# A change to a kernel

A Trainium2 kernel in raw Bass. Each change is traced through the code before it is run; then its result is given, and at the end why.

## The inputs

The reference program's inputs, by name, type and shape:

~~~text
L0_attn_x: float32 [8, 512, 128]
L0_attn_Wq: float32 [128, 128]
L0_attn_Wk: float32 [128, 128]
L0_attn_Wv: float32 [128, 128]
L0_ffn_Wqkv: float32 [6, 128, 3072]
L0_ffn_q_scale: float32 [6, 64]
L0_ffn_k_scale: float32 [6, 64]
L0_ffn_Wo: float32 [6, 1024, 128]
L0_ffn_ln_g: float32 [6, 128]
L0_ffn_ln_b: float32 [6, 128]
L0_ffn_W1: float32 [6, 128, 682]
L0_ffn_b1: float32 [6, 682]
L0_ffn_W2: float32 [6, 341, 128]
L0_ffn_b2: float32 [6, 128]
~~~

## The kernel

This version passes the check below. Parts that the changes do not touch are left out, as marked.

~~~python
from contextlib import ExitStack
import numpy as np
import concourse.bass as bass
from concourse import mybir
F32 = mybir.dt.float32
BF16 = mybir.dt.bfloat16
I32 = mybir.dt.int32
ALU = mybir.AluOpType
ACT = mybir.ActivationFunctionType
AX = mybir.AxisListType
P = 128
B, N, C = 8, 512, 128
T = N // P
EPS = 1e-5
GH, GD = 16, 8
# ... lines 16 to 21 stand in the diff
    def __init__(self, sem, per):
        self.sem, self.per = sem, per
    def at(self, batch, n):
        assert 1 <= n <= self.per
        return batch * self.per + self.per + n
    def before(self, batch):
        return batch * self.per + self.per
def rsqrt(eng, y, x, t, steps, batch, n):
    eng.tensor_scalar(y.bitcast(I32), x.bitcast(I32), -0.5, RSQRT_MAGIC, ALU.mult, ALU.add).then_inc(steps.sem, 1)
    for i in range(3):
        eng.wait_ge(steps.sem, steps.at(batch, n + 3 * i + 1))
        eng.tensor_tensor(t, y, y, ALU.mult).then_inc(steps.sem, 1)
        eng.wait_ge(steps.sem, steps.at(batch, n + 3 * i + 2))
        eng.scalar_tensor_tensor(t, t, -0.5, x, ALU.mult, ALU.mult).then_inc(steps.sem, 1)
        eng.wait_ge(steps.sem, steps.at(batch, n + 3 * i + 3))
        eng.scalar_tensor_tensor(y, t, 1.5, y, ALU.add, ALU.mult).then_inc(steps.sem, 1)
    eng.wait_ge(steps.sem, steps.at(batch, n + RSQRT_LINKS))
RSQRT_LINKS = 10
NORM_LINKS = RSQRT_LINKS + 2
def layernorm_part(nc, x_dram, ident_dram, X):
    with ExitStack() as ctx:
        sb = lambda n, s, d=F32: ctx.enter_context(nc.sbuf_tensor(n, s, d))
        sem = lambda n: ctx.enter_context(nc.semaphore(n))
        xt = sb("ln_xt", [P, B * T, C])
        xn = sb("ln_xn", [P, B * T, C])
        ident = sb("ln_ident", [P, P])
        stats = sb("ln_stats", [P, B * T, 6])
        mv = sb("ln_mv", [P, B * T, 2])
        var = sb("ln_var", [P, B * T])
        rstd = sb("ln_rstd", [P, B * T])
        tmp = sb("ln_tmp", [P, B * T])
        tr = ctx.enter_context(nc.psum_tensor("ln_tr", [P, 2, 512], F32))
# ... lines 54 to 58 left out
        def _(sp):
            sp.dma_start(xt[:], x_dram.rearrange("b (t p) c -> p (b t) c", p=P)).then_inc(loaded, 16)
            sp.dma_start(ident[:], ident_dram).then_inc(ident_loaded, 16)
        @block.vector
        def _(dve):
            dve.sem_inc(chain.sem, chain.per)
            dve.wait_ge(loaded, 16)
            for i in range(B * T):
                last = dve.bn_stats(stats[:, i, :], xt[:, i, :])
            last.then_inc(chain.sem, 1)
            dve.wait_ge(chain.sem, chain.at(0, 1))
            for i in range(B * T):
                last = dve.bn_aggr(mv[:, i, :], stats[:, i, :])
            last.then_inc(chain.sem, 1)
            dve.wait_ge(chain.sem, chain.at(0, 2))
            dve.tensor_scalar(var[:], mv[:, :, 1], EPS, None, ALU.add).then_inc(chain.sem, 1)
            dve.wait_ge(chain.sem, chain.at(0, 3))
            rsqrt(dve, rstd[:], var[:], tmp[:], chain, 0, 3)
            for i in range(B * T):
                dve.tensor_scalar(xn[:, i, :], xt[:, i, :], mv[:, i, 0:1], rstd[:, i:i + 1],
                                  ALU.subtract, ALU.mult).then_inc(normed, 1)
        @block.tensor
        def _(pe):
            pe.wait_ge(ident_loaded, 16)
            for b in range(B):
# ... lines 84 to 86 left out
                for t in range(T):
                    last = pe.transpose(tr[:, b % 2, t * P:(t + 1) * P], xn[:, b * T + t, :], ident[:])
                last.then_inc(transposed, 1)
        @block.scalar
        def _(act):
            for b in range(B):
                act.wait_ge(transposed, b + 1)
                act.copy(X[:, b, 1:1 + N], tr[:, b % 2, :]).then_inc(copied, 1)
        @block.gpsimd
        def _(pool):
            pool.memset(X[:, :, 0:1], 0.0)
def global_attention_part(nc, x_dram, w_dram, rope_dram, ident_dram, X, sum_dram, parts_dram, maxes_dram):
    with ExitStack() as ctx:
        sb = lambda n, s, d=F32: ctx.enter_context(nc.sbuf_tensor(n, s, d))
        ps = lambda n, s, d=F32: ctx.enter_context(nc.psum_tensor(n, s, d))
        sem = lambda n: ctx.enter_context(nc.semaphore(n))
        signal = lambda n, per: Signal(sem(n), per)
        w = sb("ga_w", [P, 5, P])
        rope = sb("ga_rope", [P, 2, N])
        ident = sb("ga_ident", [P, P])
        xa = sb("ga_xa", [P, N])
# ... lines 108 to 116 stand in the diff
        pt = sb("ga_pt", [P, 8, 2, N])
        os = sb("ga_os", [P, 2, N])
# ... lines 119 to 127 stand in the diff
        prod_done = signal("ga_prod_done", 4)
        v_ready = signal("ga_v_ready", 1)
        full_ready = signal("ga_full_ready", 6)
        parts_ready = signal("ga_parts_ready", 6)
        parts_out = [signal(f"ga_{n}_parts_out", 16) for n in "qk"]
        stacked = signal("ga_stacked", 16 * 4 * len(TERMS))
        s_ready = signal("ga_s_ready", 64)
        max_done = signal("ga_max_done", 64)
# ... lines 136 to 142 stand in the diff
        os_ready = signal("ga_os_ready", 4)
        ot_ready = signal("ga_ot_ready", 4)
        out_steps = signal("ga_out_steps", 8)
        x_loaded = signal("ga_x_loaded", 16)
        y_ready = signal("ga_y_ready", 1)
        stored = signal("ga_stored", 16)
# ... lines 149 to 255 stand in the diff
                dve.sem_inc(s.sem, s.per)
# ... lines 257 to 341 stand in the diff
INNER = LH * LD
WIN = 32
NW = N // WIN
SPAN = 2 * WIN
HID = C * 4 * 2 // 3
CHUNKS = tuple((k, min(P, HID - k)) for k in range(0, HID, P))
NC_ = len(CHUNKS)
MASKED = -1e30
TINY = 1e-24
V_G, V_BLN, V_B1, V_B2, NVEC = 0, 1, 2, 2 + 2 * NC_, 3 + 2 * NC_
UNITS = 4
def layers_part(nc, X, d):
    with ExitStack() as ctx:
        sb = lambda n, s, dt=F32: ctx.enter_context(nc.sbuf_tensor(n, s, dt))
        ps = lambda n, s, dt=F32: ctx.enter_context(nc.psum_tensor(n, s, dt))
        sem = lambda n: ctx.enter_context(nc.semaphore("ly_" + n))
        signal = lambda n, per: Signal(sem(n), per)
        wqk = sb("ly_wqk", [P, UNITS, 4, P])
        mvo = sb("ly_mvo", [P, LH, P])
        wv_raw = sb("ly_wv", [P, LH // 2, P])
        wo_raw = sb("ly_wo", [P, LH // 2, P])
# ... lines 363 to 367 left out
        ident = sb("ly_ident", [P, P])
        ones = sb("ly_ones", [P, P])
        heads = sb("ly_heads", [P, 32])
# ... lines 371 to 375 left out
        prod = sb("ly_prod", [P, 8, N])
# ... lines 377 to 390 left out
        pt = sb("ly_pt", [P, NW, LH // 2, WIN])
# ... lines 392 to 399 left out
        pj_ps = ps("ly_pj_ps", [P, 2, N])
        nr_ps = ps("ly_nr_ps", [P, N])
        st_ps = ps("ly_st_ps", [P, 2, 512])
        ta_ps = ps("ly_ta_ps", [P, 2, 512])
        to_ps = ps("ly_to_ps", [P, 512])
        consts, init = sem("consts"), sem("init")
# ... lines 406 to 412 left out
        proj_ready = signal("proj_ready", 16)
        sq_done = signal("sq_done", 16)
        prod_done = signal("prod_done", 32)
# ... lines 416 to 424 left out
        s_ready = signal("s_ready", 4)
# ... lines 426 to 454 left out
        def layers(eng, body, new_layer=lambda layer: None, old_layer=lambda layer: None):
            last = LAYERS - 1
            def middle(layer):
                with eng.Fori(2, B) as b:
                    n = layer * B + b
                    body((n, b), (n - 1, b - 1), (n - 2, b - 2, layer), None)
            new_layer(0)
            body((0, 0), None, None, 0)
            body((1, 1), (0, 0), None, None)
            with eng.Fori(0, last) as layer:
                middle(layer)
                n = layer * B + B
                new_layer(layer + 1)
                body((n, 0), (n - 1, B - 1), (n - 2, B - 2, layer), layer + 1)
                body((n + 1, 1), (n, 0), (n - 1, B - 1, layer), None)
# ... lines 470 to 478 left out
        def _(sp):
            for s in (core_loaded, raw_loaded, tail_loaded, kbd_loaded, qp_loaded):
                sp.sem_inc(s.sem, s.per)
# ... lines 482 to 493 left out
            for dst, src in ((tables, d["rot"]), (ident, d["ident"]), (heads, d["heads"]), (pick, d["pick"]), (ones, d["ones"]),
                             (mask, d["mask"]), (identb, d["identb"])):
                sp.dma_start(dst[:], src).then_inc(consts, 16)
            load_raw(0)
            load_tail(0)
            sp.wait_ge(init, 2)
            def new_layer(layer):
                if isinstance(layer, int) and layer == 0:
                    return
                sp.wait_ge(proj_ready.sem, proj_ready.at(layer * B - 1, proj_ready.per))
                load_core(layer)
                load_raw(layer)
            def old_layer(layer):
                sp.wait_ge(x2_done.sem, x2_done.before(layer * B + B))
                load_tail(layer + 1)
            def body(core, tail, ffn, fresh):
                if core is None:
                    return
                n, _ = core
                for g in range(UNITS):
                    sp.wait_ge(rot_done.sem, rot_done.at(n, 4 * g + 2))
                    for p in range(2):
                        for half in range(2):
                            sp.dma_start(qp[64 * half:64 * half + 64, g % 2, p], qr[64 * p:64 * p + 64, half]).then_inc(qp_loaded.sem, 16)
                    sp.wait_ge(kn_done.sem, kn_done.at(n, 2 * g + 2))
                    for p in range(2):
                        for z in range(2):
                            for half in range(2):
                                src, dst = 64 * p + 32 * z, 64 * half + 32 * z
                                sp.dma_start(kbd[dst:dst + 32, p, z, WIN:], kn[src:src + 32, half]).then_inc(kbd_loaded.sem, 16)
            layers(sp, body, new_layer, old_layer)
        @block.tensor
        def _(pe):
            for s in (mvo_ready, proj_ready, ns_ready, ss_ready, r_ready, s_ready, t_ready, xtr_ready, u_ready,
                      att_ready, mean_ready, var_ready, rb_ready, h_ready, ffn_ready):
                pe.sem_inc(s.sem, s.per)
            pe.wait_ge(consts, 16 * 7)
            def new_layer(layer):
                pe.wait_ge(core_loaded.sem, core_loaded.at(layer, core_loaded.per))
            def body(core, tail, ffn, fresh):
                n, place = core or (None, None)
                m, tail_place = tail or (None, None)
                q, ffn_place, layer = ffn or (None, None, None)
                def project(g, *tiles):
                    if g == 0:
                        pe.wait_ge(xs_ready.sem, xs_ready.at(n, 2))
                    for i in tiles:
                        k = 4 * g + i - 2
                        if k < 0:
                            pe.wait_ge(prod_done.sem, prod_done.before(n))
# ... lines 544 to 548 left out
                def square_sums(g):
# ... lines 550 to 554 left out
                    for i in range(4):
                        last = pe.matmul(nr_ps[32 * i:32 * i + 32, :], heads[:], sq[:, i, :], start=True, stop=True)
                    last.then_inc(ns_ready.sem, 1)
                def sums_by_token(g):
                    pe.wait_ge(ns_copied.sem, ns_copied.at(n, g + 1))
                    for t in range(T):
                        last = pe.matmul(nr_ps[:, 8 * t:8 * t + 8], nsum[:, t * P:(t + 1) * P], pick[:], start=True, stop=True)
                    last.then_inc(ss_ready.sem, 1)
                def spread_norms(g):
                    pe.wait_ge(rn_steps.sem, rn_steps.at(n, (g + 1) * NORM_LINKS))
                    for t in range(T):
                        last = pe.transpose(nr_ps[:, t * P:(t + 1) * P],
                                            rnx[:, t].rearrange("p h d -> p (h d)"), ident[:])
                    last.then_inc(r_ready.sem, 1)
                def scores(g, n=n):
# ... lines 570 to 579 left out
                    for t in range(T):
                        for p in range(2):
                            for c in range(4):
                                w, at = 4 * t + c, 256 * (t % 2) + 128 * p
                                last = pe.matmul(st_ps[32 * c:32 * c + 32, t // 2, at:at + 128], qp[:, g % 2, p, WIN * w:WIN * w + WIN],
                                                 kbd[:, p, :, WIN * w:WIN * w + SPAN], start=False, stop=True, skip_group_check=True)
                    last.then_inc(s_ready.sem, 1)
                def token_transposes(r):
# ... lines 588 to 591 left out
                    for i in range(8):
                        w = 8 * r + i
                        for z in range(2):
                            last = pe.matmul(st_ps[64 * z:64 * z + SPAN, i // 4, (i % 4) * P:(i % 4 + 1) * P],
                                             xs[:, WIN * w:WIN * w + SPAN], ident[:], start=True, stop=True)
                    last.then_inc(xtr_ready.sem, 1)
                def prob_transposes(g, n=n):
# ... lines 599 to 605 left out
                    for hp in range(2):
                        for t in range(T):
                            last = pe.transpose(st_ps[:, hp, t * P:(t + 1) * P], sx[:, g % 2, t, 2 * hp:2 * hp + 2, :], ident[:])
# ... lines 609 to 747 left out
                def products(g, *tiles):
                    for i in tiles:
                        dve.wait_ge(sq_done.sem, sq_done.at(n, 4 * g + i + 1))
                        for table, k in unit_tables(i):
                            if g == 0:
                                dve.wait_ge(rot_done.sem, rot_done.before(n))
                            elif i % 2 == 0:
                                dve.wait_ge(rot_done.sem, rot_done.at(n, 4 * (g - 1) + i + 2))
                            dve.tensor_tensor(prod[:, k, :], pj_ps[:, i % 2, :], rot[:, table, :], ALU.mult).then_inc(prod_done.sem, 1)
# ... lines 757 to 850 left out
        def _(act):
# ... lines 852 to 855 left out
            def body(core, tail, ffn, fresh):
# ... lines 857 to 887 left out
                def exponentials(g, n=n):
                    act.wait_ge(s_less.sem, s_less.at(n, g + 1))
                    act.activation(sx[:, g % 2], sx[:, g % 2], ACT.Exp).then_inc(p_exp.sem, 1)
# ... lines 891 to 965 left out
        def _(pool):
            for s in (rot_done, s_less, p_ready):
                pool.sem_inc(s.sem, s.per)
            def body(core, tail, ffn, fresh):
                n, place = core or (None, None)
                m, tail_place = tail or (None, None)
                q, ffn_place, layer = ffn or (None, None, None)
                def rotate(g, *tiles):
                    for i in tiles:
                        pool.wait_ge(prod_done.sem, prod_done.at(n, 8 * g + 4 * (i // 2) + 4))
                        if i < 2:
                            if g >= 2:
                                pool.wait_ge(s_ready.sem, s_ready.at(n, g - 1))
                            elif tail is not None:
                                pool.wait_ge(s_ready.sem, s_ready.at(m, g + 3))
                            dst = qr[:, i, :]
                            if g == 0:
                                pool.wait_ge(qp_loaded.sem, qp_loaded.before(n))
                            else:
                                pool.wait_ge(qp_loaded.sem, qp_loaded.at(n, 16 * 4 * g))
                        else:
                            if g == 0:
                                pool.wait_ge(kn_done.sem, kn_done.before(n))
                            else:
                                pool.wait_ge(kn_done.sem, kn_done.at(n, 2 * g))
                            dst = kr[:, i % 2, :]
                        k = 2 * i
                        pool.tensor_tensor(dst, prod[:, k, :], prod[:, k + 1, :], ALU.add if i % 2 else ALU.subtract).then_inc(rot_done.sem, 1)
                def less_max(g, n=n):
                    pool.wait_ge(s_max.sem, s_max.at(n, g + 1))
                    pool.tensor_tensor(sx[:, g % 2], sx[:, g % 2], smax[:, g % 2].unsqueeze(3).to_broadcast([P, T, 4, SPAN]),
                                       ALU.subtract).then_inc(s_less.sem, 1)
                def normal_probs(g, n=n):
                    pool.wait_ge(p_sum.sem, p_sum.at(n, 2 * g + 2))
                    pool.tensor_tensor(sx[:, g % 2], sx[:, g % 2], rsum[:, g % 2].unsqueeze(3).to_broadcast([P, T, 4, SPAN]),
                                       ALU.mult).then_inc(p_ready.sem, 1)
                C_, T_, F_ = core is not None, tail is not None, ffn is not None
                if C_: rotate(0, 0, 1)
                if T_: normal_probs(2, m)
                if C_: rotate(0, 2, 3)
                if T_: less_max(3, m)
                if C_: rotate(1, 0, 1)
                if T_: normal_probs(3, m)
                if C_: rotate(1, 2, 3); less_max(0); rotate(2, 0, 1); normal_probs(0); rotate(2, 2, 3)
                if C_: less_max(1); rotate(3, 0, 1); normal_probs(1); rotate(3, 2, 3); less_max(2)
            layers(pool, body)
def final_part(nc, sum_dram, ident_dram, X, out_dram):
    with ExitStack() as ctx:
        sb = lambda n, s: ctx.enter_context(nc.sbuf_tensor(n, s, F32))
        sem = lambda n: ctx.enter_context(nc.semaphore(n))
        part = sb("fi_part", [P, B * T, C])
        res = sb("fi_res", [P, B * T, C])
        ident = sb("fi_ident", [P, P])
        xt = sb("fi_xt", [P, 2, N])
        tr = ctx.enter_context(nc.psum_tensor("fi_tr", [P, 2, 512], F32))
        loaded, copied, transposed, added, stored = (sem("fi_" + n) for n in ("loaded", "copied", "transposed", "added", "stored"))
# ... lines 1022 to 1024 left out
        def _(sp):
            sp.dma_start(part[:], rows(sum_dram)).then_inc(loaded, 16)
            sp.dma_start(ident[:], ident_dram).then_inc(loaded, 16)
            for b in range(B):
                sp.wait_ge(added, b + 1)
                sp.dma_start(rows(out_dram)[:, b * T:(b + 1) * T], res[:, b * T:(b + 1) * T]).then_inc(stored, 16)
            sp.wait_ge(stored, 16 * B)
        @block.scalar
        def _(act):
            for b in range(B):
                if b >= 2:
                    act.wait_ge(transposed, b - 1)
                act.copy(xt[:, b % 2, :], X[:, b, 1:1 + N]).then_inc(copied, 1)
        @block.tensor
        def _(pe):
            pe.wait_ge(loaded, 32)
            for b in range(B):
# ... lines 1042 to 1044 left out
                for t in range(T):
                    last = pe.transpose(tr[:, b % 2, t * P:(t + 1) * P], xt[:, b % 2, t * P:(t + 1) * P], ident[:])
                last.then_inc(transposed, 1)
        @block.vector
        def _(dve):
            dve.wait_ge(loaded, 32)
            for b in range(B):
                dve.wait_ge(transposed, b + 1)
                dve.tensor_tensor(res[:, b * T:(b + 1) * T].rearrange("p t c -> p (t c)"), tr[:, b % 2, :],
                                  part[:, b * T:(b + 1) * T].rearrange("p t c -> p (t c)"), ALU.add).then_inc(added, 1)
def program(nc, a):
    with nc.sbuf_tensor("x_all", [P, B, 1 + N], F32) as X:
        layernorm_part(nc, a["x"], a["ident"], X)
        global_attention_part(nc, a["x"], a["ga_w"], a["ga_rope"], a["ident"], X, a["sum"], a["ga_parts"], a["ga_maxes"])
        layers_part(nc, X, a)
        final_part(nc, a["sum"], a["ident"], X, a["out"])
def rope_tables():
    f = np.float32
    inv = np.power(f(10000.0), (f(-2.0) * np.arange(GD // 2, dtype=f) / f(GD)).astype(f)).astype(f)
    ang = np.arange(N, dtype=f)[:, None] * inv[None]
    cos, sin = (np.tile(np.repeat(g(ang), 2, axis=-1).T, (GH, 1)) for g in (np.cos, np.sin))
    sign = np.where(np.arange(P) % 2 == 0, -1, 1).astype(f)
    return np.ascontiguousarray(np.stack([cos, sin * sign[:, None]], axis=1).astype(f))
def rotation_tables():
# ... lines 1069 to 1072 left out
    scale = np.power(((half + f(0.4 * LD)) / f(1.4 * LD))[None], ((t - N // 2) / f(WIN // 2))[:, None]).astype(f)
    four = [f(8.0) * np.cos(ang) * scale, f(8.0) * np.sin(ang) * scale, np.cos(ang) / scale, np.sin(ang) / scale]
    return np.ascontiguousarray(np.stack([np.tile(a.T, (4, 1)) for a in four], axis=1).astype(f))
def score_mask():
# ... lines 1077 to 1079 left out
    first = (np.arange(P)[:, None] >= WIN) | (k[None] >= WIN)
    m = np.zeros((P, T, 4, SPAN), np.float32)
    m[:] = np.where(seen, 0, MASKED)[:, None, None]
    m[:, 0] = np.where(seen & first, 0, MASKED)[:, None]
    return m.reshape(P, 2, 512)
def constants():
# ... lines 1086 to 1089 left out
    return {
        "ident": np.eye(P, dtype=np.float32),
        "ones": np.full((P, P), 1.0 / C, np.float32),
        "heads": (p[:, None] // 32 == np.arange(32)[None] % 4).astype(np.float32),
# ... lines 1094 to 1099 left out
def laid_out(i):
# ... lines 1101 to 1103 left out
    qkv = a["L0_ffn_Wqkv"].reshape(LAYERS, C, 3, LH, LD)
    qk = qkv[:, :, :2].reshape(LAYERS, C, 2, UNITS, 4, 2, HALF).transpose(0, 1, 3, 2, 5, 4, 6)
    pair = lambda m: m.reshape(LAYERS, LH // 2, P, C).transpose(0, 2, 1, 3)
    w2 = np.zeros((LAYERS, NC_, P, C), np.float32)
    vec = np.zeros((LAYERS, P, NVEC), np.float32)
    for c, (k, w) in enumerate(CHUNKS):
# ... lines 1110 to 1114 left out
    vec[:, :, V_G], vec[:, :, V_BLN], vec[:, :, V_B2] = a["L0_ffn_ln_g"], a["L0_ffn_ln_b"], a["L0_ffn_b2"]
    return {
        "x": a["L0_attn_x"],
        "ga_w": np.stack([wq, wq[:, swap], wk, wk[:, swap], wv], axis=1),
        "wqk": qk.reshape(LAYERS, C, UNITS, 4, P),
        "wv": pair(qkv[:, :, 2].reshape(LAYERS, C, INNER).transpose(0, 2, 1)),
        "wo": pair(a["L0_ffn_Wo"]),
        "w1": a["L0_ffn_W1"],
        "w2": w2.transpose(0, 2, 1, 3),
        "vec": vec,
        "gains": gains,
    }
def kernel(**inputs):
    import ml_dtypes
    import concourse.bacc as bacc
    from concourse.bass_utils import run_bass_kernel_spmd
    nc = bacc.Bacc("TRN2", target_bir_lowering=False, num_devices=1)
    arrays = {**laid_out(inputs), **constants()}
    for n in ("mask", "identb"):
        arrays[n] = arrays[n].astype(ml_dtypes.bfloat16)
# ... lines 1135 to 1141 stand in the diff
    return r.results[0]["out_dram"]
~~~

## The check

Each version is built for the chip and then run in the instruction-level simulator with its race detector on. The run must end, and the outputs must be finite and agree with the reference within bounds. A version can fail by a data race, a semaphore race, a deadlock, NaN or inf, wrong values, a read of memory that it has not written, or a refusal by the build. The simulator fills memory that was never written with NaN and refuses most reads of bytes that still belong to an earlier tile.

## Change 1, to the kernel above

~~~diff
--- before.py
+++ after.py
@@ -16,6 +16,7 @@
 GROUPS = 4
 TERMS = ((0, 0), (0, 1), (1, 0), (1, 1), (0, 2), (2, 0))
 KROWS = len(TERMS) * GD
+FIRST = 7
 AROWS = KROWS + 3
 RSQRT_MAGIC = float(0x5F3759DF)
 class Signal:
@@ -108,9 +109,9 @@
         prod = sb("ga_prod", [P, 4, N])
         full = sb("ga_full", [P, 2, 3, N])
         parts = sb("ga_parts", [P, 2, 3, N], BF16)
-        qs = sb("ga_qs", [P, GH // 2, N], BF16)
-        ks = sb("ga_ks", [P, GH // 2, N], BF16)
-        va = sb("ga_va", [P, T, GH, 32])
+        qs = sb("ga_qs", [P, 2, GH // 2, N], BF16)
+        ks = sb("ga_ks", [P, 2, GH // 2, N], BF16)
+        va = sb("ga_va", [P, 2, T, GH, 32])
         mx = sb("ga_mx", [P, GH * T])
         mfull = sb("ga_mfull", [GH * T, 3, P])
         mparts = sb("ga_mparts", [GH * T, 3, P], BF16)
@@ -119,9 +120,10 @@
         rec = sb("ga_rec", [P, T, 4])
         xraw = sb("ga_xraw", [P, T, C])
         y = sb("ga_y", [P, T, C])
+        f_ps = ps("ga_f_ps", [P, 2, N])
         s_ps = ps("ga_s_ps", [P, 4, N])
-        pv_ps = ps("ga_pv_ps", [P, 2, N])
-        aux_ps = ps("ga_aux_ps", [P, 2, N])
+        pv_ps = ps("ga_pv_ps", [P, N])
+        aux_ps = ps("ga_aux_ps", [P, N])
         consts, init = sem("ga_consts"), sem("ga_init")
         xa_ready = signal("ga_xa_ready", 1)
         proj_ready = signal("ga_proj_ready", 5)
@@ -136,7 +138,7 @@
         mt_ready = signal("ga_mt_ready", 1)
         m_steps = signal("ga_m_steps", 6)
         m_out = signal("ga_m_out", 16)
-        m_rows = signal("ga_m_rows", 16 * GH)
+        m_rows = [signal(f"ga_m_rows_{n}", 32) for n in ("first", "rest")]
         st_ready = signal("ga_st_ready", 32)
         exp_done = signal("ga_exp_done", 32)
         pv_done = signal("ga_pv_done", 16)
@@ -149,107 +151,149 @@
         block = ctx.enter_context(nc.Block())
         def place(h):
             return 64 * (h % 2), h // 2
+        def batches(eng, body):
+            body(0, 0, None, None)
+            with eng.Fori(0, B // 2 - 1) as i:
+                body(2 * i + 1, 1, 2 * i, 0)
+                body(2 * i + 2, 0, 2 * i + 1, 1)
+            body(B - 1, 1, B - 2, 0)
+            body(None, None, B - 1, 1)
         @block.sync
         def _(sp):
-            for s in (*parts_out, stacked, m_out, m_rows, x_loaded, stored):
+            for s in (*parts_out, stacked, m_out, *m_rows, x_loaded, stored):
                 sp.sem_inc(s.sem, s.per)
             sp.dma_start(w[:], w_dram).then_inc(consts, 16)
             sp.dma_start(rope[:], rope_dram).then_inc(consts, 16)
             sp.dma_start(ident[:], ident_dram).then_inc(consts, 16)
             sp.wait_ge(init, 3)
-            with sp.Fori(0, B) as b:
-                sp.wait_ge(y_ready.sem, y_ready.before(b))
-                sp.dma_start(xraw[:], x_dram[bass.ds(b, 1)].rearrange("o (t p) c -> p (o t) c", p=P)).then_inc(x_loaded.sem, 16)
-                for a in range(2):
-                    sp.wait_ge(parts_ready.sem, parts_ready.at(b, 3 * a + 3))
-                    sp.dma_start(parts_dram[bass.ds(b, 1), :, a].rearrange("o p c n -> (o p) c n"), parts[:, a]).then_inc(parts_out[a].sem, 16)
-                sp.wait_ge(st_ready.sem, st_ready.before(b))
-                for a, dst in ((0, qs), (1, ks)):
-                    sp.wait_ge(parts_out[a].sem, parts_out[a].at(b, 16))
-                    for z in range(2):
-                        for j, term in enumerate(TERMS):
-                            at = 64 * z + GD * j
-                            src = parts_dram[bass.ds(b, 1), :, a, term[a]].rearrange("o (hp z d) n -> z d (o hp) n", z=2, d=GD)
-                            sp.dma_start(dst[at:at + GD], src[z]).then_inc(stacked.sem, 16)
-                sp.wait_ge(m_steps.sem, m_steps.at(b, 6))
-                sp.dma_start(maxes_dram[bass.ds(b, 1)].rearrange("o r c n -> (o r) c n"), mparts[:]).then_inc(m_out.sem, 16)
-                sp.wait_ge(m_out.sem, m_out.at(b, 16))
-                for z in range(2):
-                    src = maxes_dram[bass.ds(b, 1)].rearrange("o (hp z t) c n -> z c (o hp) t n", z=2, t=T)[z]
-                    for hp in range(GH // 2):
-                        sp.dma_start(qs[64 * z + KROWS:64 * z + AROWS, hp].rearrange("c (t n) -> c t n", t=T), src[:, hp]).then_inc(m_rows.sem, 16)
-                sp.wait_ge(y_ready.sem, y_ready.at(b, 1))
-                sp.dma_start(sum_dram[bass.ds(b, 1)].rearrange("o (t p) c -> p (o t) c", p=P), y[:]).then_inc(stored.sem, 16)
+            def body(n, slot, b, old):
+                if b is not None:
+                    sp.wait_ge(y_ready.sem, y_ready.before(b))
+                    sp.dma_start(xraw[:], x_dram[bass.ds(b, 1)].rearrange("o (t p) c -> p (o t) c", p=P)).then_inc(x_loaded.sem, 16)
+                if n is not None:
+                    for a in range(2):
+                        sp.wait_ge(parts_ready.sem, parts_ready.at(n, 3 * a + 3))
+                        sp.dma_start(parts_dram[bass.ds(n, 1), :, a].rearrange("o p c n -> (o p) c n"), parts[:, a]).then_inc(parts_out[a].sem, 16)
+                    if b is not None:
+                        sp.wait_ge(st_ready.sem, st_ready.before(b))
+                    for a, dst in ((0, qs), (1, ks)):
+                        sp.wait_ge(parts_out[a].sem, parts_out[a].at(n, 16))
+                        for z in range(2):
+                            for j, term in enumerate(TERMS):
+                                at = 64 * z + GD * j
+                                src = parts_dram[bass.ds(n, 1), :, a, term[a]].rearrange("o (hp z d) n -> z d (o hp) n", z=2, d=GD)
+                                sp.dma_start(dst[at:at + GD, slot], src[z]).then_inc(stacked.sem, 16)
+                    sp.wait_ge(m_steps.sem, m_steps.at(n, 6))
+                    sp.dma_start(maxes_dram[bass.ds(n, 1)].rearrange("o c r n -> (o r) c n"), mparts[:]).then_inc(m_out.sem, 16)
+                    sp.wait_ge(m_out.sem, m_out.at(n, 16))
+                    src = maxes_dram[bass.ds(n, 1)].rearrange("o c (hp z t) n -> z c (o hp) (t n)", z=2, t=T)
+                    for part, heads in enumerate((slice(0, 2), slice(2, GH // 2))):
+                        for z in range(2):
+                            sp.dma_start(qs[64 * z + KROWS:64 * z + AROWS, slot, heads], src[z][:, heads]).then_inc(m_rows[part].sem, 16)
+                if b is not None:
+                    sp.wait_ge(y_ready.sem, y_ready.at(b, 1))
+                    sp.dma_start(sum_dram[bass.ds(b, 1)].rearrange("o (t p) c -> p (o t) c", p=P), y[:]).then_inc(stored.sem, 16)
+            batches(sp, body)
             sp.wait_ge(stored.sem, stored.before(B))
         @block.tensor
         def _(pe):
             for s in (proj_ready, s_ready, mt_ready, st_ready, pv_done, ot_ready):
                 pe.sem_inc(s.sem, s.per)
             pe.wait_ge(consts, 48)
-            with pe.Fori(0, B) as b:
-                pe.wait_ge(xa_ready.sem, xa_ready.at(b, 1))
-                pe.wait_ge(out_steps.sem, out_steps.before(b))
-                for i in range(4):
-                    if i >= 2:
-                        pe.wait_ge(prod_done.sem, prod_done.at(b, i - 1))
-                    pe.matmul(aux_ps[:, i % 2, :], w[:, i, :], xa[:], start=True, stop=True).then_inc(proj_ready.sem, 1)
-                pe.wait_ge(prod_done.sem, prod_done.at(b, 3))
-                for t in range(T):
-                    last = pe.matmul(aux_ps[:, 0, t * P:(t + 1) * P], xa[:, t * P:(t + 1) * P], w[:, 4, :], start=True, stop=True)
-                last.then_inc(proj_ready.sem, 1)
-                pe.wait_ge(stacked.sem, stacked.at(b, stacked.per))
-                for i in range(GH * T):
+            def body(n, slot, b, old):
+                def projections():
+                    pe.wait_ge(xa_ready.sem, xa_ready.at(n, 1))
+                    if b is not None:
+                        pe.wait_ge(m_steps.sem, m_steps.at(b, 1))
+                    for i in range(4):
+                        if i:
+                            pe.wait_ge(prod_done.sem, prod_done.at(n, i))
+                        pe.matmul(aux_ps[:], w[:, i, :], xa[:], start=True, stop=True).then_inc(proj_ready.sem, 1)
+                    pe.wait_ge(prod_done.sem, prod_done.at(n, 4))
+                    for t in range(T):
+                        last = pe.matmul(aux_ps[:, t * P:(t + 1) * P], xa[:, t * P:(t + 1) * P], w[:, 4, :], start=True, stop=True)
+                    last.then_inc(proj_ready.sem, 1)
+                def first(i):
                     z, hp = place(i // T)
                     t = i % T
-                    if i < 4:
-                        pe.wait_ge(exp_done.sem, exp_done.before(b))
+                    if i == 0:
+                        pe.wait_ge(stacked.sem, stacked.at(n, stacked.per))
+                    if i < 2:
+                        pe.wait_ge(max_done.sem, max_done.before(n))
                     else:
-                        pe.wait_ge(max_done.sem, max_done.at(b, i - 3))
-                    pe.matmul(s_ps[:, i % 4, :], qs[z:z + KROWS, hp, t * P:(t + 1) * P], ks[z:z + KROWS, hp, :],
+                        pe.wait_ge(max_done.sem, max_done.at(n, i - 1))
+                    pe.matmul(f_ps[:, i % 2, :], qs[z:z + KROWS, slot, hp, t * P:(t + 1) * P], ks[z:z + KROWS, slot, hp, :],
                               start=True, stop=True).then_inc(s_ready.sem, 1)
-                pe.wait_ge(max_done.sem, max_done.at(b, 64))
-                pe.wait_ge(prod_done.sem, prod_done.at(b, 4))
-                pe.matmul(aux_ps[0:GH * T, 1, 0:P], mx[:], ident[:], start=True, stop=True).then_inc(mt_ready.sem, 1)
-                def pv(q):
+                def transposed_maxima():
+                    pe.wait_ge(max_done.sem, max_done.at(n, 64))
+                    if b is None:
+                        pe.wait_ge(v_ready.sem, v_ready.at(n, 1))
+                    else:
+                        pe.wait_ge(out_steps.sem, out_steps.at(b, 8))
+                    pe.matmul(aux_ps[0:GH * T, 0:P], mx[:], ident[:], start=True, stop=True).then_inc(mt_ready.sem, 1)
+                def second(q, c):
+                    z, hp = place(4 * (q // T) + c)
+                    kt, pair = q % T, 2 * q + c // 2
+                    if q == 0 and c == 0:
+                        pe.wait_ge(m_rows[0].sem, m_rows[0].at(b, 32))
+                    if q == T and c == 0:
+                        pe.wait_ge(m_rows[1].sem, m_rows[1].at(b, 32))
+                    if c % 2 == 0:
+                        if pair < 2:
+                            pe.wait_ge(exp_done.sem, exp_done.before(b))
+                        else:
+                            pe.wait_ge(exp_done.sem, exp_done.at(b, pair - 1))
+                    mm = pe.matmul(s_ps[:, 2 * (pair % 2) + c % 2, :], ks[z:z + AROWS, old, hp, kt * P:(kt + 1) * P],
+                                   qs[z:z + AROWS, old, hp, :], start=True, stop=True)
+                    if c % 2 == 1:
+                        mm.then_inc(st_ready.sem, 1)
+                def pv(q, c):
                     j, kt = q // T, q % T
-                    pe.wait_ge(exp_done.sem, exp_done.at(b, 2 * q + 2))
-                    if kt == 0 and j >= 2:
-                        pe.wait_ge(os_ready.sem, os_ready.at(b, j - 1))
-                    for c in range(4):
-                        last = pe.matmul(pv_ps[32 * c:32 * c + 32, j % 2, :], va[:, kt, 4 * j + c, :],
-                                         pt[:, (2 * q + c // 2) % 8, c % 2, :], start=(kt == 0), stop=(kt == T - 1),
-                                         skip_group_check=True)
-                    last.then_inc(pv_done.sem, 1)
+                    if c == 0:
+                        pe.wait_ge(exp_done.sem, exp_done.at(b, 2 * q + 2))
+                        if q == 0:
+                            pe.wait_ge(v_ready.sem, v_ready.at(b, 1))
+                            pe.wait_ge(os_ready.sem, os_ready.before(b))
+                        elif kt == 0:
+                            pe.wait_ge(os_ready.sem, os_ready.at(b, j))
+                    mm = pe.matmul(pv_ps[32 * c:32 * c + 32, :], va[:, old, kt, 4 * j + c, :], pt[:, (2 * q + c // 2) % 8, c % 2, :],
+                                   start=(kt == 0), stop=(kt == T - 1), skip_group_check=True)
+                    if c == 3:
+                        mm.then_inc(pv_done.sem, 1)
                 def out(j):
                     pe.wait_ge(os_ready.sem, os_ready.at(b, j + 1))
-                    if j >= 2:
-                        pe.wait_ge(out_steps.sem, out_steps.at(b, 2 * j - 2))
-                    elif j == 1:
+                    if j:
+                        pe.wait_ge(out_steps.sem, out_steps.at(b, 2 * j))
+                    elif n is not None:
+                        pe.wait_ge(v_ready.sem, v_ready.at(n, 1))
+                    else:
                         pe.wait_ge(m_steps.sem, m_steps.at(b, 1))
-                    else:
-                        pe.wait_ge(v_ready.sem, v_ready.at(b, 1))
                     for t in range(T):
-                        last = pe.transpose(aux_ps[:, j % 2, t * P:(t + 1) * P], os[:, j % 2, t * P:(t + 1) * P], ident[:])
+                        last = pe.transpose(aux_ps[:, t * P:(t + 1) * P], os[:, j % 2, t * P:(t + 1) * P], ident[:])
                     last.then_inc(ot_ready.sem, 1)
-                pe.wait_ge(m_rows.sem, m_rows.at(b, m_rows.per))
-                pe.wait_ge(v_ready.sem, v_ready.at(b, 1))
-                for q in range(16):
-                    j, kt = q // T, q % T
+                if n is not None:
+                    projections()
+                if b is None:
+                    for i in range(GH * T):
+                        first(i)
+                else:
+                    for q in range(16):
+                        for c in range(4):
+                            i = 2 * 4 * (q - FIRST) + 2 * c
+                            front = n is not None and 0 <= i < GH * T
+                            if front: first(i)
+                            second(q, c)
+                            if front: first(i + 1)
+                            if q >= 1:
+                                pv(q - 1, c)
+                        if q >= 5 and q % 4 == 1:
+                            out(q // 4 - 1)
                     for c in range(4):
-                        z, hp = place(4 * j + c)
-                        pair = 2 * q + c // 2
-                        if c % 2 == 0 and pair >= 2:
-                            pe.wait_ge(exp_done.sem, exp_done.at(b, pair - 1))
-                        mm = pe.matmul(s_ps[:, 2 * (pair % 2) + c % 2, :], ks[z:z + AROWS, hp, kt * P:(kt + 1) * P],
-                                       qs[z:z + AROWS, hp, :], start=True, stop=True)
-                        if c % 2 == 1:
-                            mm.then_inc(st_ready.sem, 1)
-                    if q >= 1:
-                        pv(q - 1)
-                    if q >= 5 and q % 4 == 1:
-                        out(q // 4 - 1)
-                pv(15)
-                out(3)
+                        pv(15, c)
+                    out(3)
+                if n is not None:
+                    transposed_maxima()
+            batches(pe, body)
         @block.vector
         def _(dve):
             for s in (prod_done, max_done, m_steps, out_steps):
@@ -257,85 +301,127 @@
             dve.memset(va[:], 0.0).then_inc(init, 1)
             dve.memset(ks[:], 1.0).then_inc(init, 1)
             dve.wait_ge(init, 2)
-            dve.memset(va[:, :, :, GD:GD + 1], 1.0).then_inc(init, 1)
+            dve.memset(va[:, :, :, :, GD:GD + 1], 1.0).then_inc(init, 1)
             dve.wait_ge(consts, 48)
-            with dve.Fori(0, B) as b:
-                dve.wait_ge(full_ready.sem, full_ready.before(b))
-                for i in range(4):
-                    dve.wait_ge(proj_ready.sem, proj_ready.at(b, i + 1))
-                    dve.tensor_tensor(prod[:, i, :], aux_ps[:, i % 2, :], rope[:, i % 2, :], ALU.mult).then_inc(prod_done.sem, 1)
-                dve.wait_ge(mt_ready.sem, mt_ready.before(b))
-                for i in range(GH * T):
-                    dve.wait_ge(s_ready.sem, s_ready.at(b, i + 1))
-                    dve.tensor_reduce(mx[:, i:i + 1], s_ps[:, i % 4, :], AX.X, ALU.max).then_inc(max_done.sem, 1)
-                dve.wait_ge(mt_ready.sem, mt_ready.at(b, 1))
-                dve.wait_ge(m_out.sem, m_out.before(b))
-                dve.tensor_scalar(mfull[:, 0, :], aux_ps[0:GH * T, 1, 0:P], -1.0, None, ALU.mult).then_inc(m_steps.sem, 1)
-                for c in range(3):
-                    dve.wait_ge(m_steps.sem, m_steps.at(b, 2 * c + 1))
-                    dve.tensor_copy(mparts[:, c, :], mfull[:, c, :]).then_inc(m_steps.sem, 1)
-                    if c < 2:
-                        dve.wait_ge(m_steps.sem, m_steps.at(b, 2 * c + 2))
-                        dve.tensor_tensor(mfull[:, c + 1, :], mfull[:, c, :], mparts[:, c, :], ALU.subtract).then_inc(m_steps.sem, 1)
-                dve.wait_ge(y_ready.sem, y_ready.before(b))
-                dve.wait_ge(stored.sem, stored.before(b))
-                for j in range(GROUPS):
+            def body(n, slot, b, old):
+                def products():
+                    dve.wait_ge(full_ready.sem, full_ready.before(n))
+                    for i in range(4):
+                        dve.wait_ge(proj_ready.sem, proj_ready.at(n, i + 1))
+                        dve.tensor_tensor(prod[:, i, :], aux_ps[:], rope[:, i % 2, :], ALU.mult).then_inc(prod_done.sem, 1)
+                    dve.wait_ge(mt_ready.sem, mt_ready.before(n))
+                def maxima(step):
+                    for i in range(8 * step, 8 * step + 8):
+                        dve.wait_ge(s_ready.sem, s_ready.at(n, i + 1))
+                        dve.tensor_reduce(mx[:, i:i + 1], f_ps[:, i % 2, :], AX.X, ALU.max).then_inc(max_done.sem, 1)
+                def cut_maxima():
+                    dve.wait_ge(mt_ready.sem, mt_ready.at(n, 1))
+                    dve.wait_ge(m_out.sem, m_out.before(n))
+                    dve.tensor_scalar(mfull[:, 0, :], aux_ps[0:GH * T, 0:P], -1.0, None, ALU.mult).then_inc(m_steps.sem, 1)
+                    for c in range(3):
+                        dve.wait_ge(m_steps.sem, m_steps.at(n, 2 * c + 1))
+                        dve.tensor_copy(mparts[:, c, :], mfull[:, c, :]).then_inc(m_steps.sem, 1)
+                        if c < 2:
+                            dve.wait_ge(m_steps.sem, m_steps.at(n, 2 * c + 2))
+                            dve.tensor_tensor(mfull[:, c + 1, :], mfull[:, c, :], mparts[:, c, :], ALU.subtract).then_inc(m_steps.sem, 1)
+                def output(j):
+                    if j == 0:
+                        dve.wait_ge(y_ready.sem, y_ready.before(b))
+                        dve.wait_ge(stored.sem, stored.before(b))
                     dve.wait_ge(ot_ready.sem, ot_ready.at(b, j + 1))
-                    o = aux_ps[:, j % 2, :].rearrange("p (t c e) -> p t c e", t=T, c=4)
+                    o = aux_ps[:].rearrange("p (t c e) -> p t c e", t=T, c=4)
                     if j:
                         dve.wait_ge(out_steps.sem, out_steps.at(b, 2 * j))
                     dve.reciprocal(rec[:], o[:, :, :, GD]).then_inc(out_steps.sem, 1)
                     dve.wait_ge(out_steps.sem, out_steps.at(b, 2 * j + 1))
                     dve.tensor_tensor(y[:, :, 32 * j:32 * j + 32].rearrange("p t (c d) -> p t c d", d=GD), o[:, :, :, 0:GD],
                                       rec[:].unsqueeze(3).to_broadcast([P, T, 4, GD]), ALU.mult).then_inc(out_steps.sem, 1)
+                if n is not None:
+                    products()
+                if b is not None:
+                    output(0)
+                for step in range(8):
+                    if n is not None:
+                        maxima(step)
+                    if b is not None and FIRST + step in (10, 14):
+                        output((FIRST + step - 6) // 4)
+                if b is not None:
+                    output(3)
+                if n is not None:
+                    cut_maxima()
+            batches(dve, body)
         @block.scalar
         def _(act):
             for s in (parts_ready, v_ready, exp_done, os_ready):
                 act.sem_inc(s.sem, s.per)
             act.wait_ge(init, 3)
-            with act.Fori(0, B) as b:
-                act.wait_ge(pv_done.sem, pv_done.before(b))
-                for a in range(2):
-                    act.wait_ge(parts_out[a].sem, parts_out[a].before(b))
-                    for c in range(3):
-                        act.wait_ge(full_ready.sem, full_ready.at(b, 3 * a + c + 1))
-                        act.copy(parts[:, a, c, :], full[:, a, c, :]).then_inc(parts_ready.sem, 1)
-                act.wait_ge(proj_ready.sem, proj_ready.at(b, 5))
-                act.copy(va[:, :, :, 0:GD], aux_ps[:, 0, :].rearrange("p (t h d) -> p t h d", t=T, h=GH)).then_inc(v_ready.sem, 1)
+            def body(n, slot, b, old):
+                def cut(a, c):
+                    if n is None:
+                        return
+                    if c == 0:
+                        act.wait_ge(parts_out[a].sem, parts_out[a].before(n))
+                    act.wait_ge(full_ready.sem, full_ready.at(n, 3 * a + c + 1))
+                    act.copy(parts[:, a, c, :], full[:, a, c, :]).then_inc(parts_ready.sem, 1)
+                def copy_v():
+                    if n is None:
+                        return
+                    if b is not None:
+                        act.wait_ge(pv_done.sem, pv_done.before(b))
+                    act.wait_ge(proj_ready.sem, proj_ready.at(n, 5))
+                    act.copy(va[:, slot, :, :, 0:GD], aux_ps[:].rearrange("p (t h d) -> p t h d", t=T, h=GH)).then_inc(v_ready.sem, 1)
                 def take(j):
                     act.wait_ge(pv_done.sem, pv_done.at(b, 4 * j + 4))
                     if j >= 2:
                         act.wait_ge(ot_ready.sem, ot_ready.at(b, j - 1))
                     else:
                         act.wait_ge(ot_ready.sem, ot_ready.before(b))
-                    act.copy(os[:, j % 2, :], pv_ps[:, j % 2, :]).then_inc(os_ready.sem, 1)
-                for pair in range(32):
-                    act.wait_ge(st_ready.sem, st_ready.at(b, pair + 1))
-                    if pair >= 8 and pair % 2 == 0:
-                        act.wait_ge(pv_done.sem, pv_done.at(b, pair // 2 - 3))
-                    act.activation(pt[:, pair % 8], s_ps[:, 2 * (pair % 2):2 * (pair % 2) + 2, :], ACT.Exp,
-                                   scale=float(GD) ** -0.5).then_inc(exp_done.sem, 1)
-                    if pair >= 10 and pair % 8 == 2:
-                        take(pair // 8 - 1)
-                take(3)
+                    act.copy(os[:, j % 2, :], pv_ps[:]).then_inc(os_ready.sem, 1)
+                def exponentials(*pairs):
+                    if b is None:
+                        return
+                    for pair in pairs:
+                        act.wait_ge(st_ready.sem, st_ready.at(b, pair + 1))
+                        if pair >= 8 and pair % 2 == 0:
+                            act.wait_ge(pv_done.sem, pv_done.at(b, pair // 2 - 3))
+                        if pair < 8 and pair % 2 == 0:
+                            act.wait_ge(pv_done.sem, pv_done.before(b))
+                        act.activation(pt[:, pair % 8], s_ps[:, 2 * (pair % 2):2 * (pair % 2) + 2, :], ACT.Exp,
+                                       scale=float(GD) ** -0.5).then_inc(exp_done.sem, 1)
+                        if pair >= 10 and pair % 8 == 2:
+                            take(pair // 8 - 1)
+                cut(0, 0); cut(0, 1); copy_v(); cut(0, 2)
+                exponentials(0, 1)
+                cut(1, 0)
+                exponentials(2)
+                cut(1, 1)
+                exponentials(3)
+                cut(1, 2)
+                exponentials(*range(4, 32))
+                if b is not None:
+                    take(3)
+            batches(act, body)
         @block.gpsimd
         def _(pool):
             for s in (xa_ready, full_ready, y_ready):
                 pool.sem_inc(s.sem, s.per)
-            with pool.Fori(0, B) as b:
-                pool.wait_ge(proj_ready.sem, proj_ready.before(b))
-                pool.tensor_copy(xa[:], X[:, bass.ds(b, 1), 1:1 + N].rearrange("p o n -> p (o n)")).then_inc(xa_ready.sem, 1)
-                pool.wait_ge(parts_ready.sem, parts_ready.before(b))
-                for a in range(2):
-                    pool.wait_ge(prod_done.sem, prod_done.at(b, 2 * a + 2))
-                    pool.tensor_tensor(full[:, a, 0, :], prod[:, 2 * a, :], prod[:, 2 * a + 1, :], ALU.add).then_inc(full_ready.sem, 1)
-                    for c in range(2):
-                        pool.wait_ge(full_ready.sem, full_ready.at(b, 3 * a + c + 1))
-                        pool.wait_ge(parts_ready.sem, parts_ready.at(b, 3 * a + c + 1))
-                        pool.tensor_tensor(full[:, a, c + 1, :], full[:, a, c, :], parts[:, a, c, :], ALU.subtract).then_inc(full_ready.sem, 1)
-                pool.wait_ge(x_loaded.sem, x_loaded.at(b, 16))
-                pool.wait_ge(out_steps.sem, out_steps.at(b, 8))
-                pool.tensor_tensor(y[:], y[:], xraw[:], ALU.add).then_inc(y_ready.sem, 1)
+            def body(n, slot, b, old):
+                if n is not None:
+                    pool.wait_ge(proj_ready.sem, proj_ready.before(n))
+                    pool.tensor_copy(xa[:], X[:, bass.ds(n, 1), 1:1 + N].rearrange("p o n -> p (o n)")).then_inc(xa_ready.sem, 1)
+                    pool.wait_ge(parts_ready.sem, parts_ready.before(n))
+                    for a in range(2):
+                        pool.wait_ge(prod_done.sem, prod_done.at(n, 2 * a + 2))
+                        pool.tensor_tensor(full[:, a, 0, :], prod[:, 2 * a, :], prod[:, 2 * a + 1, :], ALU.add).then_inc(full_ready.sem, 1)
+                        for c in range(2):
+                            pool.wait_ge(full_ready.sem, full_ready.at(n, 3 * a + c + 1))
+                            pool.wait_ge(parts_ready.sem, parts_ready.at(n, 3 * a + c + 1))
+                            pool.tensor_tensor(full[:, a, c + 1, :], full[:, a, c, :], parts[:, a, c, :], ALU.subtract).then_inc(full_ready.sem, 1)
+                if b is not None:
+                    pool.wait_ge(x_loaded.sem, x_loaded.at(b, 16))
+                    pool.wait_ge(out_steps.sem, out_steps.at(b, 8))
+                    pool.tensor_tensor(y[:], y[:], xraw[:], ALU.add).then_inc(y_ready.sem, 1)
+            batches(pool, body)
 LAYERS = 6
 LH, LD = 16, 64
 HALF = LD // 2
@@ -1135,7 +1221,7 @@
     arrays = {n: np.ascontiguousarray(v) for n, v in arrays.items()}
     aps = {n: nc.dram_tensor("in_" + n, v.shape, mybir.dt.from_np(v.dtype), kind="ExternalInput").ap() for n, v in arrays.items()}
     for n, shape, dt, kind in (("sum", (B, N, C), F32, "Internal"), ("ga_parts", (B, P, 2, 3, N), BF16, "Internal"),
-                               ("ga_maxes", (B, GH * T, 3, P), BF16, "Internal"), ("out", (B, N, C), F32, "ExternalOutput")):
+                               ("ga_maxes", (B, 3, GH * T, P), BF16, "Internal"), ("out", (B, N, C), F32, "ExternalOutput")):
         aps[n] = nc.dram_tensor(n + "_dram", shape, dt, kind=kind).ap()
     program(nc, aps)
     r = run_bass_kernel_spmd(nc, [{"in_" + n: v for n, v in arrays.items()}], core_ids=[0])
~~~

### Trace

1. Hunks in order.
- Constants: `FIRST = 7` is new.
- SBUF: `qs`, `ks` and `va` gain a slot axis of 2.
- PSUM: `f_ps` [P,2,N] is new; `pv_ps` and `aux_ps` shrink from two banks to one.
- Semaphores: `m_rows` becomes two signals of 32.
- `batches` is new: front batch `n`, back batch `b`, slots `slot` and `old`.
- sync: loads, stacking and the row DMAs are split between `n` and `b`.
- tensor: closures `projections`, `first`, `transposed_maxima`, `second`, `pv`, `out`, with the c loop interleaving `second`, `first` and `pv`.
- vector: `products`, `maxima`, `output`, `cut_maxima`.
- scalar: `cut`, `copy_v`, `take`, `exponentials`.
- gpsimd: guarded halves.
- DRAM: `ga_maxes` becomes (B,3,GH*T,P).

2. Space. PSUM holds f 2 + s 4 + pv 1 + aux 1 = 8 banks of 2 KiB, which is exactly the 8 banks per partition. In SBUF, qs and ks grow to 16 KiB each and va to 2·4·16·32·4 = 16 KiB, beside pt at 32 KiB, full 12, prod 8, parts 6 and X about 16; this is well below the limit. No matmul output exceeds 512 fp32 columns. Space gives no refusal.

3. `batches` trips: body(0,0,None,None); Fori i=0..2 gives (1,1,0,0),(2,0,1,1) up to (5,1,4,0),(6,0,5,1); then (7,1,6,0) and (None,None,7,1). Each batch is front once and back once, and `old` equals the slot it had as front. The Signal counts `at(batch, n)` therefore stay consecutive.

4. Row DMAs. `maxes_dram` as "z c (o hp) (t n)": the row index is 4·(2hp+z)+t, so t steps 128 elements and n steps 1, which merge into 512. The write "o c r n -> (o r) c n" is [64,3,128], as `mparts` is. Parts hold 2 and 6 heads, with 2 DMAs each, 32 increments, equal to `per`. `second` waits on part 0 at q=0 (hp 0,1) and on part 1 at q=4 (hp 2 upwards). The index arithmetic agrees.

5. Slot reuse: could the stacking of n overwrite rows that batch n−2 still reads? `sp.wait_ge(st_ready.sem, st_ready.before(b))` with b=n−1 covers every `second` of n−2, since each odd-c matmul increments st_ready and matmuls complete in program order. For va, `act.wait_ge(pv_done.sem, pv_done.before(b))` covers all pv of n−2. Both are ordered.

6. First body, n=0, b=None. `projections` uses the single aux bank: projection i waits `prod_done.at(n, i)`, and V waits prod_done 4. DVE `products` waits proj_ready i+1, so the two alternate. ACT runs `cut(0,0); cut(0,1); copy_v()`; copy_v needs proj_ready 5, which needs only DVE's four products. Pool's full_ready chain needs prod_done 2, then parts_ready, which the cuts supply. `first(i)` waits max_done i−1 over two f_ps banks; DVE reduces each in turn. transposed_maxima waits max_done 64 and v_ready. cut_maxima then reaches m_steps 6, and sp issues both row parts. This body completes on all engines.

7. Second body, n=1, b=0, tensor. `projections` waits `m_steps.at(0,1)`, DVE's read of the transposed maxima, so aux is free. DVE computes products, then `output(0)` waits ot_ready 1 of batch 0. ACT cuts parts of a=0, runs copy_v, then exponentials in order, with cuts between pairs 1 and 4. The cuts need full_ready of n=1, supplied by Pool from products. Nothing stops here.

8. pv_ps with one bank. The writers are the matmuls of `pv`; the reader is `take(j)`: `act.copy(os[:, j % 2, :], pv_ps[:])`. The new wait is `elif kt == 0: pe.wait_ge(os_ready.sem, os_ready.at(b, j))`: group j may start only after take(j−1). That is the right protection for data. The question is whether ACT can reach take(0) before PE needs it.

9. Tensor queue for b=0, by hand. q=0: four `second`, st_ready gains 1 at c=1 and 1 at c=3, so two per q. After q=4 the count in the batch is 10, and pv(0)..pv(3) have been issued at q=1..4, so pv_done reaches 4. At q=5, c=0: `i = 8*(5-7)+0 = -16`, so `front` is false. `second(5,0)` has pair 10, waits exp_done 9, issues, and makes no increment since c is even. Next comes `pv(4, 0)`: q=4 gives j=1, kt=0. It waits exp_done 10 (pairs 0..9, all fed), then `os_ready.at(b, 1)` = 0·4+4+1 = 5.

10. ACT queue at the same point. os_ready starts at 4 by `act.sem_inc(s.sem, s.per)`; its only other increment is in `take`. take(0) is called under `if pair >= 10 and pair % 8 == 2: take(pair // 8 - 1)`, after the activation of pair 10. That activation is behind `act.wait_ge(st_ready.sem, st_ready.at(b, pair + 1))`, the eleventh st_ready of the batch. The eleventh comes from `second(5,1)`, which has c=1. On the tensor queue that matmul stands after `pv(4,0)`.

11. The cycle: PE at pv(4,0) waits for os_ready 1; take(0) sits behind exponential 10; exponential 10 waits for st_ready 11; second(5,1) sits behind pv(4,0). Could PE pass the wait? The Trainium skill's page on TensorE says its queue only pulls LDWEIGHTS ahead, while matmuls start and complete in program order. Could another line increment os_ready? None printed does. In the old code the whole `second` loop for a q preceded `pv(q-1)`, and two banks made the wait begin at j>=2, so the cycle did not exist.

12. Does exponential 10 have another way in? `exponentials(*range(4, 32))` is a plain ordered loop, and pair 9 calls no take, since 9 < 10. The same shape recurs at j=2: pv(8,0) waits os_ready 2, while take(1) sits behind pair 18, fed by second(9,1). The alignment is systematic, independent of timing.

13. Remaining places, briefly. Without this stop, out(1) would wait out_steps 2, given by DVE's output(0), which precedes the maxima; output(1) at step 3 follows out(1) at q=9; output(2) at step 7 follows out(2) at q=13. transposed_maxima waits out_steps 8. Those orders agree. pt slots for pairs below 8 are covered by `pv_done.before(b)`.

14. Weighing. Up to the stop, every shared buffer examined has an ordering wait: aux through prod_done, v_ready and m_steps, f_ps through max_done, qs and ks through stacked and st_ready. No earlier race or refusal is visible in the printed lines. The stall at pv(4,0) of batch 0 is certain on every schedule and comes before any output of global attention is stored. The forecast is a deadlock between the tensor and scalar engines, with the others then waiting on them.

Verdict before the run: it deadlocks (chance of passing: 3 in 100).

### Result

The version deadlocked.

~~~text
DeadlockException: Deadlock detected!
simulate(): machine quiescent with 29 timeline(s) still parked — deadlock:
  Core 0: PE waits for ACT, ACT waits for PE.
  The program has branches, so an instruction said to be still to come may never run.
  Core 0: PE is stuck at I-911 (Matmult, kernel.py:259): ga_os_ready (Sem127) is 4 and must be >= 5. ACT I-3752 
~~~

## Trying a fix

Steps 9 to 12 found this fault. The message's PE wait is `pv(4, 0)` of batch 0: `ga_os_ready` is 4 and must be >= 5. Its ACT part is cut. `take(j)` must precede the exponential whose scores stand behind that wait; pairs 9, 17 and 25 permit this.

~~~diff
--- before.py
+++ after.py
@@ -389,5 +389,5 @@
                         act.activation(pt[:, pair % 8], s_ps[:, 2 * (pair % 2):2 * (pair % 2) + 2, :], ACT.Exp,
                                        scale=float(GD) ** -0.5).then_inc(exp_done.sem, 1)
-                        if pair >= 10 and pair % 8 == 2:
+                        if pair >= 9 and pair % 8 == 1:
                             take(pair // 8 - 1)
                 cut(0, 0); cut(0, 1); copy_v(); cut(0, 2)
~~~

After pair 9, `take(0)` needs four counts of `pv_done`; `pv(3, 3)` gives the fourth before PE reaches `pv(4, 0)`. Pairs 17 and 25 repeat this for groups 1 and 2. `take(2)` needs `out(0)`, issued at q=5, and `take(3)` stays last. No count or buffer changes. The remaining risk is a race later in the program that the stop hid; the printed waits cover the buffers, so passing is likely. Chance of passing: 88 in 100.

The patched version passed the check.

The run confirms that the patched version ends in the simulator without a race and with values in bounds; it was not run on a chip. The patch cures the fault: `take` now needs only matmuls issued before the wait it releases, for groups 0, 1 and 2. It adds no wait and gives up no possible overlap, because pair 10 could not be fed before `take(0)` anyway. The single `pv_ps` bank and the interleaving stay, and no other printed place needs mending.

## Why change 1 failed

The deciding rule is queue order: a wait on PE may not depend on an ACT instruction that itself needs a matmul issued after that wait. The order comes from the code, and the Trainium skill's page on TensorE says that matmuls keep program order, so a chip would hang too (not run). Before the change, a second `pv_ps` bank with waits from j=2, and all of `second` for a q issued before `pv(q - 1)`, protected these lines.

The trace in hindsight. The forecast was right, and by the real cause; steps 9 to 12 decided it and hold. One wording in step 4 is wrong without effect: the parts hold 2 and 6 head pairs, that is 4 and 12 heads, since each `hp` entry serves both `z`. The pass of the patched version, which still has the one-bank `pv_ps`, settles that the reuse orders in steps 5, 8 and 13 satisfy the checker; it settles nothing for the chip.

To carry over. When a PSUM double buffer is cut to one bank and its matmuls are interleaved with those feeding the draining engine, place the new wait on the PE queue and check that the drain needs nothing issued after it, including a half-finished pair whose increment comes later.
